# A change to a kernel

A Trainium2 kernel in raw Bass. Each change is traced through the code before it is run; then its result is given, and at the end why.

## The inputs

From the reference program:

~~~python
kernel_name = 'mk_adaln_attn_ffn_d1_seqx_r4_1d57a6'
~~~

The reference program's inputs, by name, type and shape:

~~~text
x: float32 [32, 64, 1024]
cond_128: float32 [32, 128]
fside_S_0: float32 [64]
L0_cond_W0: float32 [128, 128]
L0_cond_b0: float32 [128]
L0_cond_W1: float32 [128, 128]
L0_cond_b1: float32 [128]
L0_cond_W2: float32 [128, 8]
L0_cond_b2: float32 [8]
L0_cond_weight: float32 [8, 64, 64, 1]
L0_cond_bias_k: float32 [8, 64]
L0_attn_Wqkv: float32 [1024, 1088]
L0_attn_Wo: float32 [1024, 1024]
L0_cond2_weight: float32 [64, 16, 9]
L0_cond2_c_weight: float32 [64, 128]
L0_ffn_weight: float32 [1024, 1024]
L0_ffn_lora_A: float32 [8, 1024, 16]
L0_ffn_lora_B: float32 [8, 16, 1024]
L0_ffn_gw1: float32 [32, 1024]
L0_ffn_gb1: float32 [32]
L0_ffn_ln_gamma: float32 [32]
L0_ffn_ln_beta: float32 [32]
L0_ffn_gw2: float32 [8, 32]
L0_ffn_gb2: float32 [8]
~~~

## The kernel

This version passes the check below. Parts that the changes do not touch are left out, as marked.

~~~python
from contextlib import ExitStack
import numpy as np
import concourse.bass as bass
from concourse import mybir
F32 = mybir.dt.float32
F32R = mybir.dt.float32r
ALU = mybir.AluOpType
ACT = mybir.ActivationFunctionType
AX = mybir.AxisListType
P = 128
BS, CH, L = 32, 64, 1024
PAIRS = BS // 2
KC = L // P
NH, HD = 32, 32
QKV = NH * HD + 2 * HD
EX = 8
R = 16
GH = 4 * EX
LG = EX * R + GH
TAPS, PH = 9, 4
LP = L // PH
N_TOK = BS * CH
CAPACITY = int(3.0 * N_TOK / EX)
HALF = 1024
NEG = -1e30
N_COND = 10
COND_ATT = 4
COND_ROWS = 8
COND_AGG = 5
GATE_VAR = 7
GATE_GAP = 24
GATE_STEPS = 29
def wait_past(eng, semaphore, value):
    if not isinstance(value, int) or value > 0:
        eng.wait_ge(semaphore, value)
def build(nc, xt, xp, emb_t, c_w0, c_b0, c_w1, c_b1, c_w2, c_b2, c_w, c_bk, wq, wkv, wo, tab, ident_d,
          conv_w, cw_t, fside, ffn_w, lg_w, lora_b, gate_c, out):
    agg_d = nc.dram_tensor("agg_d", (BS, CH, CH), F32, kind="Internal").ap()
    aggb_d = nc.dram_tensor("aggb_d", (PAIRS, P), F32, kind="Internal").ap()
    ctxb_d = nc.dram_tensor("ctxb_d", (PAIRS, P), F32, kind="Internal").ap()
    x1_d = nc.dram_tensor("x1_d", (PAIRS, P, L), F32, kind="Internal").ap()
    ctx = ExitStack()
    with ctx:
        def sb(name, shape, dt=F32, stack=ctx):
            return stack.enter_context(nc.sbuf_tensor(name, shape, dt))
        def sem(name):
            return ctx.enter_context(nc.semaphore(name))
        w_hi = sb("w_hi", [P, KC, L], F32R)
        w_lo = sb("w_lo", [P, KC, L], F32R)
        stage = sb("stage", [P, 2, L])
        ident = sb("ident", [P, P])
        wc = sb("wc", [P, 2, 3, P])
        a_mem = ExitStack()
        early = ExitStack()
        cw_sb = sb("cw_sb", [EX, CH * CH], F32, early)
        agg_sb = sb("agg_sb", [BS, CH * CH], F32, early)
        early.close()
        wo_hi = sb("wo_hi", [P, KC, L], F32R, a_mem)
        wo_lo = sb("wo_lo", [P, KC, L], F32R, a_mem)
        x_hi = sb("x_hi", [P, KC, P], F32R, a_mem)
        x_lo = sb("x_lo", [P, KC, P], F32R, a_mem)
        tab_sb = sb("tab_sb", [P, NH, CH], F32, a_mem)
        sc = sb("sc", [P, NH, CH], F32, a_mem)
        pt = sb("pt", [P, NH // 2, P], F32, a_mem)
        qt = sb("qt", [P, KC, P], F32, a_mem)
        xt_sb = sb("xt_sb", [P, KC, P], F32, a_mem)
        y = sb("y", [P, L], F32, a_mem)
        wkv_sb = sb("wkv_sb", [P, KC, 2 * HD], F32, a_mem)
        bdk = sb("bdk", [P, 2, 4, CH], F32, a_mem)
        bdagg = sb("bdagg", [P, 2, 2, CH], F32, a_mem)
        bdv = sb("bdv", [P, 2, 2 * HD], F32, a_mem)
        aggb = sb("aggb", [P, P], F32, a_mem)
        yk4 = sb("yk4", [P, 4, HD], F32, a_mem)
        yv = sb("yv", [P, HD], F32, a_mem)
        ones = sb("ones", [P, P], F32, a_mem)
        cs_q = sb("cs_q", [P, KC + 1], F32, a_mem)
# ... lines 77 to 92 left out
        early = ExitStack()
        wsum = sb("wsum", [P, QKV], F32, early)
        wsumk4 = sb("wsumk4", [P, 4, HD], F32, early)
        emb_sb = sb("emb_sb", [P, BS], F32, early)
        cwt_sb = sb("cwt_sb", [P, CH], F32, early)
        w0_sb = sb("w0_sb", [P, P], F32, early)
        w1_sb = sb("w1_sb", [P, P], F32, early)
        early.close()
        at_hi = sb("at_hi", [P, KC, P], F32R, a_mem)
        at_lo = sb("at_lo", [P, KC, P], F32R, a_mem)
        xres = sb("xres", [P, L], F32, a_mem)
        a_mem.close()
        acc = sb("acc", [P, PAIRS, L])
        x4 = sb("x4", [P, 4, LP + 2])
        ctxb = sb("ctxb", [P, P])
        cv = sb("cv", [P, 2, KC, P])
        cv_hi = sb("cv_hi", [P, 2, KC, P], F32R)
        cv_lo = sb("cv_lo", [P, 2, KC, P], F32R)
        lgw = sb("lgw", [P, KC, LG])
        x1r = sb("x1r", [P, L])
        tmp_a = sb("tmp_a", [P, PAIRS, EX * R])
        gc = sb("gc", [P, 3 * GH + EX * GH + 2 * EX])
        g_in = sb("g_in", [P, GH])
# ... lines 116 to 129 left out
        tmpw = sb("tmpw", [P, 2, EX * R])
        tt_sb = sb("tt_sb", [P, 2, P])
        rows3 = "p a b -> p (a b)"
        places = [stage[:, 0, :], stage[:, 1, :], sc[:, 0:16, :].rearrange(rows3), sc[:, 16:32, :].rearrange(rows3),
                  pt[:, 0:8, :].rearrange(rows3), pt[:, 8:16, :].rearrange(rows3), xres[:],
                  xt_sb[:].rearrange(rows3), y[:]]
        PLACE = [0, 1, 2, 3, 4, 5, 0, 1] + [6, 0, 1, 6, 0, 1, 6, 0] + [1, 0, 7, 8, 1, 0, 7, 8]
        def before_in_place(n):
            return max((m for m in range(n) if PLACE[m] == PLACE[n]), default=None)
        def landed(eng, n):
            eng.wait_ge(ld_stage[PLACE[n]], 16 * (PLACE[:n + 1].count(PLACE[n])))
        slot = [ctx.enter_context(nc.psum_tensor(f"slot{i}", [P, HALF], F32)) for i in range(3)]
        bank6 = ctx.enter_context(nc.psum_tensor("bank6", [P, 512], F32))
        bank7 = ctx.enter_context(nc.psum_tensor("bank7", [P, 512], F32))
        ld_cond, ld_const, ld_late = sem("ld_cond"), sem("ld_const"), sem("ld_late")
        ld_wkv = sem("ld_wkv")
# ... lines 146 to 149 left out
        agg_act, agg_dve = sem("agg_act"), sem("agg_dve")
        w_hi_done, w_lo_done, w_sum_done = sem("w_hi_done"), sem("w_lo_done"), sem("w_sum_done")
        wsum_kv, cs_psum, cs_ready = sem("wsum_kv"), sem("cs_psum"), sem("cs_ready")
        x_hi_ready, x_lo_ready, y_psum, y_ready = sem("x_hi_ready"), sem("x_lo_ready"), sem("y_psum"), sem("y_ready")
        qt_psum, qt_ready, vv_psum = sem("qt_psum"), sem("qt_ready"), sem("vv_psum")
        aggb_picked, bdv_ready = sem("aggb_picked"), sem("bdv_ready")
        score_psum, score_ready, max_ready = sem("score_psum"), sem("score_ready"), sem("max_ready")
        shifted, exp_ready, sum_ready = sem("shifted"), sem("exp_ready"), sem("sum_ready")
        rsum_ready, prob_ready, pt_psum, pt_ready = sem("rsum_ready"), sem("prob_ready"), sem("pt_psum"), sem("pt_ready")
        at_psum, at_hi_ready, at_lo_ready = sem("at_psum"), sem("at_hi_ready"), sem("at_lo_ready")
        wo_psum, x1_ready = sem("wo_psum"), sem("x1_ready")
        ld_b, ld_x4, ld_ctx, ld_x1r, st_out = sem("ld_b"), sem("ld_x4"), sem("ld_ctx"), sem("ld_x1r"), sem("st_out")
        pads_zero, conv_psum, cv_ready = sem("pads_zero"), sem("conv_psum"), sem("cv_ready")
        cv_hi_ready, cv_lo_ready, lg_psum, lg_ready = sem("cv_hi_ready"), sem("cv_lo_ready"), sem("lg_psum"), sem("lg_ready")
        main_psum, acc_ready = sem("main_psum"), sem("acc_ready")
# ... lines 165 to 167 left out
        LAST = PAIRS - 1
        flat = "p a b -> p (a b)"
        block = ctx.enter_context(nc.Block())
        @block.sync
        def _(sp):
            sp.dma_start(xt_sb[:], xt[0]).then_inc(ld_xt, 16)
            conds = ((emb_sb[:], emb_t), (w0_sb[:], c_w0), (b01_sb[:, 0:1], c_b0), (w1_sb[:], c_w1),
                     (b01_sb[:, 1:2], c_b1), (w2_sb[:], c_w2), (b2_sb[:], c_b2), (bk_sb[:], c_bk),
                     (cwt_sb[:], cw_t), (fs_sb[:], fside))
            assert len(conds) == N_COND
            for t, s in conds:
                sp.dma_start(t, s).then_inc(ld_cond, 16)
            sp.dma_start(ident[:], ident_d).then_inc(ld_const, 16)
            sp.dma_start(cw_sb[:], c_w).then_inc(ld_const, 16)
            def stage_in(n, src):
                m = before_in_place(n)
                if m is not None:
                    sp.wait_ge(w_hi_done, m + 1)
                    sp.wait_ge(w_lo_done, m + 1)
                    if m < KC:
                        sp.wait_ge(w_sum_done, m + 1)
                sp.dma_start(places[PLACE[n]], src).then_inc(ld_stage[PLACE[n]], 16)
            for c in range(KC):
                stage_in(c, wq[c])
            sp.dma_start(wkv_sb[:], wkv).then_inc(ld_wkv, 16)
            sp.wait_ge(agg_act, 2)
            sp.wait_ge(agg_dve, 2)
            sp.dma_start(agg_d.rearrange("b i o -> b (i o)"), agg_sb[:]).then_inc(st_rows, 16)
# ... lines 196 to 200 left out
            def load_agg(n):
                for b in range(2):
                    for r in range(2):
                        sp.dma_start(bdagg[CH * b:CH * b + CH, b, r, :], agg_d[2 * n + b]).then_inc(ld_agg, 16)
                sp.dma_start(aggb[:], aggb_d[n].partition_broadcast(P)).then_inc(ld_aggb, 16)
            load_agg(0)
            for c in range(3):
                stage_in(KC + c, wo[c])
            sp.dma_start(tab_sb[:], tab).then_inc(ld_late, 16)
            sp.dma_start(wc[:], conv_w).then_inc(ld_late, 16)
            def next_x(n):
                sp.wait_ge(y_psum, n)
                sp.dma_start(xt_sb[:], xt[n]).then_inc(ld_xt, 16)
            def next_agg(n):
                sp.wait_ge(vv_psum, n)
                sp.wait_ge(qt_ready, n)
                load_agg(n)
            def residual(n):
                wait_past(sp, st_x1, 16 * n)
                sp.dma_start(xres[:], xp[n]).then_inc(ld_xres, 16)
            def store_x1(n):
                sp.wait_ge(x1_ready, n + 1)
                sp.dma_start(x1_d[n], xres[:]).then_inc(st_x1, 16)
# ... lines 224 to 230 left out
            def a_loads(i):
                next_agg(i + 1)
                residual(i - 1)
                next_x(i + 2)
                store_x1(i - 1)
# ... lines 236 to 238 left out
            next_agg(LAST)
            residual(LAST - 2)
            for c in range(4):
                if c == 2:
                    sp.wait_ge(y_psum, PAIRS)
                if c == 3:
                    sp.wait_ge(qt_psum, PAIRS)
                stage_in(2 * KC + c, ffn_w[c])
            store_x1(LAST - 2)
            residual(LAST - 1)
            def load_x4(n):
                for ph in range(PH):
                    sp.dma_start(x4[32 * ph:32 * ph + 32, :, 1:LP + 1],
                                 x1_d[n][:, LP * ph:LP * ph + LP].rearrange("(g c) l -> c g l", g=4)
                                 ).then_inc(ld_x4, 16)
            def load_ctx(n):
                sp.dma_start(ctxb[:], ctxb_d[n].partition_broadcast(P)).then_inc(ld_ctx, 16)
            sp.wait_ge(pads_zero, 1)
            load_x4(0)
            load_ctx(0)
            for c in range(4, KC):
                stage_in(2 * KC + c, ffn_w[c])
            store_x1(LAST - 1)
            residual(LAST)
            sp.wait_ge(conv_psum, 1)
            sp.dma_start(lgw[:], lg_w).then_inc(ld_b, 16)
            sp.dma_start(gc[:], gate_c).then_inc(ld_b, 16)
            sp.dma_start(x1r[:], x1_d[0]).then_inc(ld_x1r, 16)
            sp.wait_ge(st_x1, 32)
            load_x4(1)
            sp.wait_ge(cv_ready, 1)
            load_ctx(1)
            store_x1(LAST)
            sp.wait_ge(st_x1, 16 * PAIRS)
            sp.dma_start(lb_sb[:], lora_b).then_inc(ld_b, 16)
            def b_next(n):
                sp.wait_ge(conv_psum, n)
                load_x4(n)
                sp.wait_ge(cv_ready, n)
                load_ctx(n)
            def b_residual(n):
                sp.wait_ge(acc_ready, n)
                sp.dma_start(x1r[:], x1_d[n]).then_inc(ld_x1r, 16)
            with sp.Fori(1, LAST) as i:
                b_next(i + 1)
                b_residual(i)
            b_residual(LAST)
            with sp.Fori(0, PAIRS) as i:
                sp.wait_ge(out_ready, i + 1)
                sp.dma_start(out[i], acc[:, bass.ds(i, 1), :].rearrange("p a n -> p (a n)")).then_inc(st_out, 16)
            sp.wait_ge(st_out, 16 * PAIRS)
        @block.tensor
        def _(pe):
            def split_product(dst, a_hi, a_lo, b_hi, b_lo, before=lambda c: None):
                for c in range(KC):
                    before(c)
                    for t, (a, b) in enumerate(((a_hi, b_hi), (a_hi, b_lo), (a_lo, b_hi))):
                        for k in range(2):
                            m = pe.matmul(dst[:, 512 * k:512 * k + 512], a(c), b[:, c, 512 * k:512 * k + 512],
                                          start=(c == 0 and t == 0), stop=(c == KC - 1 and t == 2))
                return m
            pe.wait_ge(ld_cond, 16 * N_COND)
            pe.matmul(bank7[:, 0:BS], w0_sb[:], emb_sb[:], start=True, stop=True).then_inc(cond_pe, 1)
            pe.wait_ge(cond_act, 1)
            pe.matmul(bank7[:, BS:2 * BS], w1_sb[:], h_sb[:, 0, :], start=True, stop=True).then_inc(cond_pe, 1)
# ... lines 304 to 322 left out
            def products(n, before=lambda c: None):
                pe.wait_ge(x_hi_ready, n + 1)
                pe.wait_ge(x_lo_ready, n + 1)
                split_product(slot[2], lambda c: x_hi[:, c, :], lambda c: x_lo[:, c, :], w_hi, w_lo, before)
                for c in range(KC):
                    m = pe.matmul(bank6[:, 0:2 * HD], xt_sb[:, c, :], wkv_sb[:, c, :],
                                  start=(c == 0), stop=(c == KC - 1))
                m.then_inc(y_psum, 1)
            def mix_q(n):
                pe.wait_ge(y_ready, n + 1)
                pe.wait_ge(ld_agg, 64 * (n + 1))
                for c in range(KC):
                    pe.matmul(slot[2][:, P * c:P * c + P].rearrange("p (b o) -> p b o", b=2),
                              y[:, P * c:P * c + P], bdagg[:, :, 0, :], start=True, stop=True)
                pe.matmul(bank6[:, P:2 * P].rearrange("p (b o) -> p b o", b=2), yk4[:, :, :].rearrange(flat),
                          bdagg[:, :, 0, :], start=True, stop=True).then_inc(qt_psum, 1)
            def mix_v(n):
                for b in range(2):
                    m = pe.matmul(bank7[:, HD * b:HD * b + HD], bdagg[:, b, :, :].rearrange(flat), yv[:],
                                  start=True, stop=True)
                m.then_inc(vv_psum, 1)
# ... lines 344 to 359 left out
            def attend(i):
                pe.wait_ge(pt_ready, 2 * i + 2)
                pe.wait_ge(bdv_ready, i + 1)
                for b in range(2):
                    for eo in range(2):
                        m = pe.matmul(slot[2][CH * eo:CH * eo + CH, 512 * b:512 * b + 512]
                                      .rearrange("p (c t) -> p c t", c=KC), bdv[:, b, :],
                                      pt[:, eo::2, CH * b:CH * b + CH], start=True, stop=True)
                m.then_inc(at_psum, 1)
            def project(n):
                pe.wait_ge(at_hi_ready, n + 1)
                pe.wait_ge(at_lo_ready, n + 1)
                split_product(slot[1], lambda c: at_hi[:, c, :], lambda c: at_lo[:, c, :], wo_hi, wo_lo
                              ).then_inc(wo_psum, 1)
            def chunk_split(c):
                pe.wait_ge(w_hi_done, c + 1)
                pe.wait_ge(w_lo_done, c + 1)
            pe.wait_ge(agg_act, 2)
            pe.wait_ge(ld_wkv, 16)
            products(0, chunk_split)
            pe.wait_ge(wsum_kv, 2)
            pe.wait_ge(w_sum_done, KC)
# ... lines 382 to 415 left out
            pe.wait_ge(at_lo_ready, LAST)
            attend(LAST)
            def conv(n):
                pe.wait_ge(ld_x4, 64 * (n + 1))
                for g in range(4):
                    for j in range(2):
                        for s in range(3):
                            m = pe.matmul(slot[0][:, 512 * j:512 * j + 512].rearrange("p (a t) -> p a t", a=PH)
                                          [:, :, 32 * g:32 * g + 32],
                                          x4[:, g, P * j + s:P * j + s + P], wc[:, g % 2, s, :],
                                          start=(s == 0), stop=(s == 2))
                m.then_inc(conv_psum, 1)
            def gate_and_lora(n, u):
                pe.wait_ge(cv_ready, n + 1)
                wait_past(pe, lg_ready, n)
                for c in range(KC):
                    m = pe.matmul(bank6[:, 0:LG], cv[:, u, c, :], lgw[:, c, :], start=(c == 0), stop=(c == KC - 1))
                m.then_inc(lg_psum, 1)
            def dense(n, u):
                pe.wait_ge(cv_hi_ready, n + 1)
                pe.wait_ge(cv_lo_ready, n + 1)
                wait_past(pe, acc_ready, n)
                split_product(slot[1], lambda c: cv_hi[:, u, c, :], lambda c: cv_lo[:, u, c, :], w_hi, w_lo
                              ).then_inc(main_psum, 1)
            pe.wait_ge(ld_late, 32)
            conv(0)
            project(LAST)
            chunk_split(3 * KC - 1)
            pe.wait_ge(ld_b, 32)
            def two_pairs(i):
                for u in range(2):
                    pe.wait_ge(cv_ready, 2 * i + u + 1)
                    conv(2 * i + u + 1)
                    gate_and_lora(2 * i + u, u)
                    dense(2 * i + u, u)
# ... lines 451 to 484 left out
        def _(act):
            act.wait_ge(ld_xt, 16)
            act.activation(x_hi[:], xt_sb[:], ACT.Copy).then_inc(x_hi_ready, 1)
            act.wait_ge(ld_cond, 16 * N_COND)
            for t in range(2):
# ... lines 490 to 493 left out
            act.activation(att[:], att[:], ACT.Exp, bias=att_s[:, 0:1], accum_out=att_s[:, 1:2]).then_inc(cond_act, 1)
            def split_hi(n, dst, c):
                landed(act, n)
                act.activation(dst[:, c, :], places[PLACE[n]], ACT.Copy).then_inc(w_hi_done, 1)
            def x_high(n):
                act.wait_ge(ld_xt, 16 * (n + 1))
                act.activation(x_hi[:], xt_sb[:], ACT.Copy).then_inc(x_hi_ready, 1)
            def y_copy(n):
                act.wait_ge(y_psum, n + 1)
                act.activation(y[:], slot[2][:], ACT.Copy)
                act.activation(yk4[:], bank6[:, 0:HD].unsqueeze(1).to_broadcast([P, 4, HD]), ACT.Copy)
                act.activation(yv[:], bank6[:, HD:2 * HD], ACT.Copy).then_inc(y_ready, 1)
            def exps(i):
                for hh in range(2):
                    act.wait_ge(shifted, 2 * i + hh + 1)
                    half = sc[:, 16 * hh:16 * hh + 16, :]
                    act.activation(half, half, ACT.Exp).then_inc(exp_ready, 1)
            def pt_copy(i):
                for hh in range(2):
                    act.wait_ge(pt_psum, 2 * i + hh + 1)
                    act.activation(pt[:, 8 * hh:8 * hh + 8, :], slot[hh][:].rearrange("p (h t) -> p h t", h=8),
                                   ACT.Copy).then_inc(pt_ready, 1)
            def at_high(i):
                act.wait_ge(at_psum, i + 1)
                act.activation(at_hi[:, :, :].rearrange("p c (b t) -> p b c t", b=2),
                               slot[2][:].rearrange("p (b c t) -> p b c t", b=2, c=KC), ACT.Copy
                               ).then_inc(at_hi_ready, 1)
            for c in range(2):
                split_hi(c, w_hi, c)
            for g in (0, 2):
                act.wait_ge(cond_pe, COND_AGG + g + 1)
                act.activation(agg_sb[:, HALF * g:HALF * g + HALF], slot[g % 3][0:BS, :], ACT.Copy
                               ).then_inc(agg_act, 1)
            for c in range(2, KC):
                split_hi(c, w_hi, c)
            y_copy(0)
            x_high(1)
            exps(0)
# ... lines 532 to 538 left out
            def pair(i):
                exps(i)
                y_copy(i + 1)
                pt_copy(i)
                x_high(i + 2)
                at_high(i)
# ... lines 545 to 547 left out
            y_copy(LAST)
            pt_copy(LAST - 1)
            for c in range(4):
                split_hi(2 * KC + c, w_hi, c)
            at_high(LAST - 1)
            exps(LAST)
            for c in range(4, KC):
                split_hi(2 * KC + c, w_hi, c)
            pt_copy(LAST)
            at_high(LAST)
            def conv_high(n, u):
                act.wait_ge(cv_ready, n + 1)
                act.activation(cv_hi[:, u, :, :], cv[:, u, :, :], ACT.Copy).then_inc(cv_hi_ready, 1)
            def lg_copy(n):
                act.wait_ge(lg_psum, n + 1)
                wait_past(act, gate_dve, GATE_STEPS * n)
                act.activation(tmp_a[:, bass.ds(n, 1), :], bank6[:, 0:EX * R].unsqueeze(1), ACT.Copy)
                act.activation(g_in[:], bank6[:, EX * R:LG], ACT.Copy).then_inc(lg_ready, 1)
            def gate_parts(n):
                act.wait_ge(gate_dve, GATE_STEPS * n + GATE_VAR)
                act.activation(g_s[:, 2:3], g_s[:, 1:2], ACT.Sqrt).then_inc(gate_act, 1)
                act.wait_ge(gate_dve, GATE_STEPS * n + GATE_GAP)
                act.activation(g_s[:, 5:6], g_s[:, 4:5], ACT.Exp).then_inc(gate_act, 1)
# ... lines 571 to 587 left out
            def turned_copy(i):
                for u in range(2):
                    act.wait_ge(tt_psum, 2 * i + u + 1)
                    wait_past(act, lb_psum, 2 * i)
                    act.activation(tt_sb[:, u, :], turned[u][:, 0:P], ACT.Copy).then_inc(tt_ready, 1)
# ... lines 593 to 599 left out
            def x_low(n):
                pool.wait_ge(x_hi_ready, n + 1)
                pool.tensor_tensor(x_lo[:], xt_sb[:], x_hi[:].bitcast(F32), ALU.subtract).then_inc(x_lo_ready, 1)
# ... lines 603 to 628 left out
            def conv_low(n, u):
                pool.wait_ge(cv_hi_ready, n + 1)
                pool.tensor_tensor(cv_lo[:, u, :, :], cv[:, u, :, :], cv_hi[:, u, :, :].bitcast(F32), ALU.subtract
                                   ).then_inc(cv_lo_ready, 1)
# ... lines 633 to 637 left out
            def weigh(n, u):
                pool.tensor_tensor(tmpw[:, u, :].rearrange("p (a e r) -> p a e r", a=1, r=R),
                                   tmp_a[:, bass.ds(n, 1), :].rearrange("p a (e r) -> p a e r", r=R),
                                   wmix[:, bass.ds(n, 1), :].unsqueeze(3).to_broadcast([P, 1, EX, R]), ALU.mult
                                   ).then_inc(tmpw_ready, 1)
# ... lines 643 to 649 left out
        def _(dve):
            def cond(ins, value):
                ins.then_inc(cond_dve, 1)
                dve.wait_ge(cond_dve, value)
# ... lines 654 to 662 left out
            dve.wait_ge(cond_pe, COND_AGG)
            dve.tensor_copy(rows[:, 0, :], bank7[0:BS, 192:192 + CH]).then_inc(cond_dve, 1)
            dve.tensor_copy(rows[:, 1, :], bank7[0:BS, 320:320 + CH]).then_inc(cond_dve, 1)
            dve.tensor_copy(aggb_c[:], bank7[:, 256:256 + BS]).then_inc(cond_dve, 1)
            def split_lo(n, dst_hi, dst_lo, c):
                dve.wait_ge(w_hi_done, n + 1)
                dve.tensor_tensor(dst_lo[:, c, :], places[PLACE[n]], dst_hi[:, c, :].bitcast(F32), ALU.subtract
                                  ).then_inc(w_lo_done, 1)
            split_lo(0, w_hi, w_lo, 0)
            split_lo(1, w_hi, w_lo, 1)
            for g in (1, 3):
                dve.wait_ge(cond_pe, COND_AGG + g + 1)
                dve.tensor_copy(agg_sb[:, HALF * g:HALF * g + HALF], slot[g % 3][0:BS, :]).then_inc(agg_dve, 1)
            for c in range(2, KC):
                split_lo(c, w_hi, w_lo, c)
            dve.wait_ge(ld_wkv, 16)
            dve.tensor_reduce(wsum[:, L:QKV], wkv_sb[:].rearrange("p c n -> p n c"), AX.X, ALU.add).then_inc(wsum_kv, 1)
            dve.wait_ge(wsum_kv, 1)
            dve.tensor_copy(wsumk4[:], wsum[:, L:L + HD].unsqueeze(1).to_broadcast([P, 4, HD])).then_inc(wsum_kv, 1)
            dve.wait_ge(cs_psum, 1)
            dve.tensor_copy(cs_q[:], bank7[:, 128:128 + KC + 1]).then_inc(cs_ready, 1)
            dve.tensor_copy(cs_v[:], bank7[:, 160:160 + HD]).then_inc(cs_ready, 1)
            dve.wait_ge(cs_ready, 2)
            def mixed_q(n):
                dve.wait_ge(qt_psum, n + 1)
                dve.wait_ge(ld_aggb, 16 * (n + 1))
                for c in range(KC):
                    dve.scalar_tensor_tensor(out=qt[:, c, :], in0=aggb[:], scalar=cs_q[:, c:c + 1],
                                             in1=slot[2][:, P * c:P * c + P], op0=ALU.mult, op1=ALU.add)
                for j in range(4):
                    q = slice(32 * j, 32 * j + 32)
                    last = dve.scalar_tensor_tensor(
                        out=bdk[q, :, j, :], in0=aggb[q, :].rearrange("p (b k) -> p b k", b=2),
                        scalar=cs_q[q, KC:KC + 1], in1=bank6[q, P:2 * P].rearrange("p (b k) -> p b k", b=2),
                        op0=ALU.mult, op1=ALU.add)
                last.then_inc(qt_ready, 1)
            def mixed_v(n):
                dve.wait_ge(vv_psum, n + 1)
                dve.tensor_copy(aggb_p[:], aggb_c[:, bass.ds(2 * n, 2)]).then_inc(aggb_picked, 1)
                dve.wait_ge(aggb_picked, n + 1)
                for b in range(2):
                    for r in range(2):
                        q = slice(CH * r, CH * r + CH)
                        last = dve.scalar_tensor_tensor(
                            out=bdv[q, b, HD * r:HD * r + HD], in0=cs_v[q, :], scalar=aggb_p[q, b:b + 1],
                            in1=bank7[q, HD * b:HD * b + HD], op0=ALU.mult, op1=ALU.add)
                last.then_inc(bdv_ready, 1)
            dve.wait_ge(zeroed, 4)
            dve.wait_ge(cond_dve, COND_ROWS)
            dve.wait_ge(ld_late, 32)
            mixed_q(0)
            mixed_v(0)
            def softmax_parts(i):
                for hh in range(2):
                    half = sc[:, 16 * hh:16 * hh + 16, :]
                    dve.wait_ge(score_psum, 2 * i + hh + 1)
                    dve.scalar_tensor_tensor(out=half, in0=slot[hh][:].rearrange("p (h k) -> p h k", h=16),
                                             scalar=HD ** -0.5, in1=tab_sb[:, 16 * hh:16 * hh + 16, :],
                                             op0=ALU.mult, op1=ALU.add).then_inc(score_ready, 1)
                    dve.wait_ge(score_ready, 2 * i + hh + 1)
                    dve.tensor_reduce(mx[:, 16 * hh:16 * hh + 16], half, AX.X, ALU.max).then_inc(max_ready, 1)
                for hh in range(2):
                    half = sc[:, 16 * hh:16 * hh + 16, :]
                    dve.wait_ge(exp_ready, 2 * i + hh + 1)
                    dve.tensor_reduce(sm[:, 16 * hh:16 * hh + 16], half, AX.X, ALU.add).then_inc(sum_ready, 1)
                    dve.wait_ge(sum_ready, 2 * i + hh + 1)
                    dve.reciprocal(rs[:, 16 * hh:16 * hh + 16], sm[:, 16 * hh:16 * hh + 16]).then_inc(rsum_ready, 1)
            def residual(n):
                dve.wait_ge(wo_psum, n + 1)
                dve.wait_ge(ld_xres, 16 * (n + 1))
                dve.tensor_tensor(xres[:], slot[1][:], xres[:], ALU.add).then_inc(x1_ready, 1)
            def at_low(i):
                dve.wait_ge(at_hi_ready, i + 1)
                split = "p c (b t) -> p b c t"
                dve.tensor_tensor(at_lo[:, :, :].rearrange(split, b=2),
                                  slot[2][:].rearrange("p (b c t) -> p b c t", b=2, c=KC),
                                  at_hi[:, :, :].bitcast(F32).rearrange(split, b=2), ALU.subtract
                                  ).then_inc(at_lo_ready, 1)
# ... lines 741 to 751 left out
                mixed_v(i + 1)
            softmax_parts(LAST - 1)
            mixed_q(LAST)
            dve.memset(x4[:, :, 0:1], 0.0)
            dve.memset(x4[:, :, LP + 1:LP + 2], 0.0).then_inc(pads_zero, 1)
            for c in range(4):
                split_lo(2 * KC + c, w_hi, w_lo, c)
            residual(LAST - 2)
            at_low(LAST - 1)
            mixed_v(LAST)
            softmax_parts(LAST)
            for c in range(4, KC):
                split_lo(2 * KC + c, w_hi, w_lo, c)
            residual(LAST - 1)
            at_low(LAST)
            def conv_sum(n, u):
                dve.wait_ge(conv_psum, n + 1)
                dve.wait_ge(ld_ctx, 16 * (n + 1))
                dve.tensor_tensor(cv[:, u, :, :], slot[0][:].rearrange("p (c t) -> p c t", c=KC),
                                  ctxb[:].unsqueeze(1).to_broadcast([P, KC, P]), ALU.add).then_inc(cv_ready, 1)
            def dense_sum(n):
                dve.wait_ge(main_psum, n + 1)
                dve.wait_ge(ld_x1r, 16 * (n + 1))
                dve.tensor_tensor(acc[:, bass.ds(n, 1), :], slot[1][:].unsqueeze(1), x1r[:].unsqueeze(1), ALU.add
                                  ).then_inc(acc_ready, 1)
# ... lines 777 to 783 left out
                def step(ins):
                    steps[0] += 1
                    ins.then_inc(gate_dve, 1)
                    dve.wait_ge(gate_dve, GATE_STEPS * n + steps[0])
# ... lines 788 to 858 left out
def _phased(a):
    return a.reshape(*a.shape[:-1], LP, PH).swapaxes(-1, -2).reshape(a.shape)
def _layout(i):
# ... lines 862 to 872 left out
    a["c_b2"] = np.tile(i["L0_cond_b2"], (BS, 1))
# ... lines 874 to 882 left out
    a["tab"] = np.concatenate([tab, tab]).astype(np.float32)
    a["ident_d"] = np.eye(P, dtype=np.float32)
    w = i["L0_cond2_weight"]
    cw = np.zeros((PH, 32, 2, 3, PH, 32), np.float32)
    for s in range(3):
        for qi in range(PH):
            for po in range(PH):
                t = 4 * (s - 1) + qi - po + TAPS // 2
                if 0 <= t < TAPS:
                    for g in range(4):
                        at = 16 * (g % 2)
                        cw[qi, at:at + 16, g // 2, s, po, at:at + 16] = w[16 * g:16 * g + 16, :, t].T
    a["conv_w"] = cw.reshape(P, 2, 3, P)
    a["cw_t"] = i["L0_cond2_c_weight"].T
    a["fside"] = i["fside_S_0"].reshape(1, CH)
    def in_rows(m):
        return m.reshape(2, P, PH, -1).transpose(1, 0, 2, 3).reshape(P, KC, -1)
    a["ffn_w"] = in_rows(_phased(i["L0_ffn_weight"].T)).transpose(1, 0, 2)
    lora_a = i["L0_ffn_lora_A"].transpose(1, 0, 2).reshape(L, EX * R)
    a["lg_w"] = in_rows(np.concatenate([lora_a, i["L0_ffn_gw1"].T], 1))
    a["lora_b"] = _phased(i["L0_ffn_lora_B"].reshape(EX * R, L))
    a["gate_c"] = np.tile(np.concatenate([i["L0_ffn_gb1"], i["L0_ffn_ln_gamma"], i["L0_ffn_ln_beta"],
# ... lines 905 to 907 left out
def kernel(**inputs):
# ... lines 909 to 913 left out
    for name, a in host.items():
        arrays[f"in_{name}"] = a
        args[name] = nc.dram_tensor(f"in_{name}", a.shape, mybir.dt.from_np(a.dtype), kind="ExternalInput").ap()
    out = nc.dram_tensor("out_0", (PAIRS, P, L), F32, kind="ExternalOutput").ap()
# ... lines 918 to 921 left out
~~~

## The check

Each version is built for the chip and then run in the instruction-level simulator with its race detector on. The run must end, and the outputs must be finite and agree with the reference within bounds. A version can fail by a data race, a semaphore race, a deadlock, NaN or inf, wrong values, a read of memory that it has not written, or a refusal by the build. The simulator fills memory that was never written with NaN and refuses most reads of bytes that still belong to an earlier tile.

## Change 1, to the kernel above

~~~diff
--- before.py
+++ after.py
@@ -17,8 +17,11 @@
 R = 16
 GH = 4 * EX
 LG = EX * R + GH
-TAPS, PH = 9, 4
+TAPS, PH = 9, 8
 LP = L // PH
+GROUPS = 4
+GC = CH // GROUPS
+Y_CUT = 416
 N_TOK = BS * CH
 CAPACITY = int(3.0 * N_TOK / EX)
 HALF = 1024
@@ -45,11 +48,17 @@
             return stack.enter_context(nc.sbuf_tensor(name, shape, dt))
         def sem(name):
             return ctx.enter_context(nc.semaphore(name))
-        w_hi = sb("w_hi", [P, KC, L], F32R)
-        w_lo = sb("w_lo", [P, KC, L], F32R)
-        stage = sb("stage", [P, 2, L])
+        weights = ExitStack()
+        wq_hi = sb("wq_hi", [P, KC, QKV], F32R, weights)
+        wq_lo = sb("wq_lo", [P, KC, QKV], F32R, weights)
+        weights.close()
+        wd_hi = sb("wd_hi", [P, KC, L], F32R)
+        wd_lo = sb("wd_lo", [P, KC, L], F32R)
+        wc = sb("wc", [P, GROUPS, 2, P])
+        assert 2 * QKV == 2 * L + P
+        stage = sb("stage", [P, L])
+        x8 = sb("x8", [P, 2 * GROUPS, LP + 1])
         ident = sb("ident", [P, P])
-        wc = sb("wc", [P, 2, 3, P])
         a_mem = ExitStack()
         early = ExitStack()
         cw_sb = sb("cw_sb", [EX, CH * CH], F32, early)
@@ -57,6 +66,9 @@
         early.close()
         wo_hi = sb("wo_hi", [P, KC, L], F32R, a_mem)
         wo_lo = sb("wo_lo", [P, KC, L], F32R, a_mem)
+        late = ExitStack()
+        spare = sb("spare", [P, L], F32, late)
+        late.close()
         x_hi = sb("x_hi", [P, KC, P], F32R, a_mem)
         x_lo = sb("x_lo", [P, KC, P], F32R, a_mem)
         tab_sb = sb("tab_sb", [P, NH, CH], F32, a_mem)
@@ -65,7 +77,6 @@
         qt = sb("qt", [P, KC, P], F32, a_mem)
         xt_sb = sb("xt_sb", [P, KC, P], F32, a_mem)
         y = sb("y", [P, L], F32, a_mem)
-        wkv_sb = sb("wkv_sb", [P, KC, 2 * HD], F32, a_mem)
         bdk = sb("bdk", [P, 2, 4, CH], F32, a_mem)
         bdagg = sb("bdagg", [P, 2, 2, CH], F32, a_mem)
         bdv = sb("bdv", [P, 2, 2 * HD], F32, a_mem)
@@ -95,6 +106,7 @@
         wsumk4 = sb("wsumk4", [P, 4, HD], F32, early)
         emb_sb = sb("emb_sb", [P, BS], F32, early)
         cwt_sb = sb("cwt_sb", [P, CH], F32, early)
+        wkv_sb = sb("wkv_sb", [P, KC, 2 * HD], F32, early)
         w0_sb = sb("w0_sb", [P, P], F32, early)
         w1_sb = sb("w1_sb", [P, P], F32, early)
         early.close()
@@ -103,13 +115,12 @@
         xres = sb("xres", [P, L], F32, a_mem)
         a_mem.close()
         acc = sb("acc", [P, PAIRS, L])
-        x4 = sb("x4", [P, 4, LP + 2])
+        x1r = sb("x1r", [P, L])
         ctxb = sb("ctxb", [P, P])
         cv = sb("cv", [P, 2, KC, P])
         cv_hi = sb("cv_hi", [P, 2, KC, P], F32R)
         cv_lo = sb("cv_lo", [P, 2, KC, P], F32R)
         lgw = sb("lgw", [P, KC, LG])
-        x1r = sb("x1r", [P, L])
         tmp_a = sb("tmp_a", [P, PAIRS, EX * R])
         gc = sb("gc", [P, 3 * GH + EX * GH + 2 * EX])
         g_in = sb("g_in", [P, GH])
@@ -130,10 +141,10 @@
         tmpw = sb("tmpw", [P, 2, EX * R])
         tt_sb = sb("tt_sb", [P, 2, P])
         rows3 = "p a b -> p (a b)"
-        places = [stage[:, 0, :], stage[:, 1, :], sc[:, 0:16, :].rearrange(rows3), sc[:, 16:32, :].rearrange(rows3),
+        places = [stage[:], x8[:].rearrange(rows3)[:, 0:L], sc[:, 0:16, :].rearrange(rows3), sc[:, 16:32, :].rearrange(rows3),
                   pt[:, 0:8, :].rearrange(rows3), pt[:, 8:16, :].rearrange(rows3), xres[:],
-                  xt_sb[:].rearrange(rows3), y[:]]
-        PLACE = [0, 1, 2, 3, 4, 5, 0, 1] + [6, 0, 1, 6, 0, 1, 6, 0] + [1, 0, 7, 8, 1, 0, 7, 8]
+                  xt_sb[:].rearrange(rows3), y[:], spare[:]]
+        PLACE = [0, 1, 2, 3, 4, 5, 0, 1] + [6, 0, 1, 6, 0, 1, 6, 0] + [0, 7, 9, 8, 0, 7, 9, 8]
         def before_in_place(n):
             return max((m for m in range(n) if PLACE[m] == PLACE[n]), default=None)
         def landed(eng, n):
@@ -150,6 +161,7 @@
         agg_act, agg_dve = sem("agg_act"), sem("agg_dve")
         w_hi_done, w_lo_done, w_sum_done = sem("w_hi_done"), sem("w_lo_done"), sem("w_sum_done")
         wsum_kv, cs_psum, cs_ready = sem("wsum_kv"), sem("cs_psum"), sem("cs_ready")
+        wkv_hi_done, wkv_lo_done, kv_ready = sem("wkv_hi_done"), sem("wkv_lo_done"), sem("kv_ready")
         x_hi_ready, x_lo_ready, y_psum, y_ready = sem("x_hi_ready"), sem("x_lo_ready"), sem("y_psum"), sem("y_ready")
         qt_psum, qt_ready, vv_psum = sem("qt_psum"), sem("qt_ready"), sem("vv_psum")
         aggb_picked, bdv_ready = sem("aggb_picked"), sem("bdv_ready")
@@ -158,7 +170,7 @@
         rsum_ready, prob_ready, pt_psum, pt_ready = sem("rsum_ready"), sem("prob_ready"), sem("pt_psum"), sem("pt_ready")
         at_psum, at_hi_ready, at_lo_ready = sem("at_psum"), sem("at_hi_ready"), sem("at_lo_ready")
         wo_psum, x1_ready = sem("wo_psum"), sem("x1_ready")
-        ld_b, ld_x4, ld_ctx, ld_x1r, st_out = sem("ld_b"), sem("ld_x4"), sem("ld_ctx"), sem("ld_x1r"), sem("st_out")
+        ld_b, ld_x8, ld_ctx, ld_x1r, st_out = sem("ld_b"), sem("ld_x8"), sem("ld_ctx"), sem("ld_x1r"), sem("st_out")
         pads_zero, conv_psum, cv_ready = sem("pads_zero"), sem("conv_psum"), sem("cv_ready")
         cv_hi_ready, cv_lo_ready, lg_psum, lg_ready = sem("cv_hi_ready"), sem("cv_lo_ready"), sem("lg_psum"), sem("lg_ready")
         main_psum, acc_ready = sem("main_psum"), sem("acc_ready")
@@ -177,6 +189,7 @@
             assert len(conds) == N_COND
             for t, s in conds:
                 sp.dma_start(t, s).then_inc(ld_cond, 16)
+            sp.dma_start(wkv_sb[:], wkv).then_inc(ld_wkv, 16)
             sp.dma_start(ident[:], ident_d).then_inc(ld_const, 16)
             sp.dma_start(cw_sb[:], c_w).then_inc(ld_const, 16)
             def stage_in(n, src):
@@ -189,7 +202,6 @@
                 sp.dma_start(places[PLACE[n]], src).then_inc(ld_stage[PLACE[n]], 16)
             for c in range(KC):
                 stage_in(c, wq[c])
-            sp.dma_start(wkv_sb[:], wkv).then_inc(ld_wkv, 16)
             sp.wait_ge(agg_act, 2)
             sp.wait_ge(agg_dve, 2)
             sp.dma_start(agg_d.rearrange("b i o -> b (i o)"), agg_sb[:]).then_inc(st_rows, 16)
@@ -207,7 +219,6 @@
             for c in range(3):
                 stage_in(KC + c, wo[c])
             sp.dma_start(tab_sb[:], tab).then_inc(ld_late, 16)
-            sp.dma_start(wc[:], conv_w).then_inc(ld_late, 16)
             def next_x(n):
                 sp.wait_ge(y_psum, n)
                 sp.dma_start(xt_sb[:], xt[n]).then_inc(ld_xt, 16)
@@ -239,23 +250,25 @@
             next_agg(LAST)
             residual(LAST - 2)
             for c in range(4):
-                if c == 2:
+                if c == 1:
                     sp.wait_ge(y_psum, PAIRS)
                 if c == 3:
                     sp.wait_ge(qt_psum, PAIRS)
                 stage_in(2 * KC + c, ffn_w[c])
             store_x1(LAST - 2)
             residual(LAST - 1)
-            def load_x4(n):
-                for ph in range(PH):
-                    sp.dma_start(x4[32 * ph:32 * ph + 32, :, 1:LP + 1],
-                                 x1_d[n][:, LP * ph:LP * ph + LP].rearrange("(g c) l -> c g l", g=4)
-                                 ).then_inc(ld_x4, 16)
+            def load_x8(n):
+                for qi in range(PH):
+                    ph, first = (qi + PH // 2) % PH, int(qi < PH // 2)
+                    sp.dma_start(x8[GC * qi:GC * qi + GC, :, first:first + LP],
+                                 x1_d[n][:, LP * ph:LP * ph + LP].rearrange("(g c) l -> c g l", c=GC)
+                                 ).then_inc(ld_x8, 16)
             def load_ctx(n):
                 sp.dma_start(ctxb[:], ctxb_d[n].partition_broadcast(P)).then_inc(ld_ctx, 16)
             sp.wait_ge(pads_zero, 1)
-            load_x4(0)
+            load_x8(0)
             load_ctx(0)
+            sp.dma_start(wc[:], conv_w).then_inc(ld_late, 16)
             for c in range(4, KC):
                 stage_in(2 * KC + c, ffn_w[c])
             store_x1(LAST - 1)
@@ -265,7 +278,7 @@
             sp.dma_start(gc[:], gate_c).then_inc(ld_b, 16)
             sp.dma_start(x1r[:], x1_d[0]).then_inc(ld_x1r, 16)
             sp.wait_ge(st_x1, 32)
-            load_x4(1)
+            load_x8(1)
             sp.wait_ge(cv_ready, 1)
             load_ctx(1)
             store_x1(LAST)
@@ -273,7 +286,7 @@
             sp.dma_start(lb_sb[:], lora_b).then_inc(ld_b, 16)
             def b_next(n):
                 sp.wait_ge(conv_psum, n)
-                load_x4(n)
+                load_x8(n)
                 sp.wait_ge(cv_ready, n)
                 load_ctx(n)
             def b_residual(n):
@@ -293,10 +306,14 @@
                 for c in range(KC):
                     before(c)
                     for t, (a, b) in enumerate(((a_hi, b_hi), (a_hi, b_lo), (a_lo, b_hi))):
-                        for k in range(2):
-                            m = pe.matmul(dst[:, 512 * k:512 * k + 512], a(c), b[:, c, 512 * k:512 * k + 512],
+                        at = 0
+                        for d in dst:
+                            m = pe.matmul(d, a(c), b[:, c, at:at + d.shape[1]],
                                           start=(c == 0 and t == 0), stop=(c == KC - 1 and t == 2))
+                            at += d.shape[1]
                 return m
+            def banks(s):
+                return [slot[s][:, 0:512], slot[s][:, 512:1024]]
             pe.wait_ge(ld_cond, 16 * N_COND)
             pe.matmul(bank7[:, 0:BS], w0_sb[:], emb_sb[:], start=True, stop=True).then_inc(cond_pe, 1)
             pe.wait_ge(cond_act, 1)
@@ -323,18 +340,18 @@
             def products(n, before=lambda c: None):
                 pe.wait_ge(x_hi_ready, n + 1)
                 pe.wait_ge(x_lo_ready, n + 1)
-                split_product(slot[2], lambda c: x_hi[:, c, :], lambda c: x_lo[:, c, :], w_hi, w_lo, before)
-                for c in range(KC):
-                    m = pe.matmul(bank6[:, 0:2 * HD], xt_sb[:, c, :], wkv_sb[:, c, :],
-                                  start=(c == 0), stop=(c == KC - 1))
-                m.then_inc(y_psum, 1)
+                split_product([slot[2][:, 0:Y_CUT], slot[2][:, 512:512 + Y_CUT], bank6[:, 0:QKV - 2 * Y_CUT]],
+                              lambda c: x_hi[:, c, :], lambda c: x_lo[:, c, :], wq_hi, wq_lo, before
+                              ).then_inc(y_psum, 1)
             def mix_q(n):
                 pe.wait_ge(y_ready, n + 1)
                 pe.wait_ge(ld_agg, 64 * (n + 1))
                 for c in range(KC):
+                    if c == 2 * Y_CUT // P:
+                        pe.wait_ge(kv_ready, n + 1)
                     pe.matmul(slot[2][:, P * c:P * c + P].rearrange("p (b o) -> p b o", b=2),
                               y[:, P * c:P * c + P], bdagg[:, :, 0, :], start=True, stop=True)
-                pe.matmul(bank6[:, P:2 * P].rearrange("p (b o) -> p b o", b=2), yk4[:, :, :].rearrange(flat),
+                pe.matmul(bank6[:, 2 * P:3 * P].rearrange("p (b o) -> p b o", b=2), yk4[:, :, :].rearrange(flat),
                           bdagg[:, :, 0, :], start=True, stop=True).then_inc(qt_psum, 1)
             def mix_v(n):
                 for b in range(2):
@@ -369,13 +386,14 @@
             def project(n):
                 pe.wait_ge(at_hi_ready, n + 1)
                 pe.wait_ge(at_lo_ready, n + 1)
-                split_product(slot[1], lambda c: at_hi[:, c, :], lambda c: at_lo[:, c, :], wo_hi, wo_lo
+                split_product(banks(1), lambda c: at_hi[:, c, :], lambda c: at_lo[:, c, :], wo_hi, wo_lo
                               ).then_inc(wo_psum, 1)
             def chunk_split(c):
                 pe.wait_ge(w_hi_done, c + 1)
                 pe.wait_ge(w_lo_done, c + 1)
             pe.wait_ge(agg_act, 2)
-            pe.wait_ge(ld_wkv, 16)
+            pe.wait_ge(wkv_hi_done, 1)
+            pe.wait_ge(wkv_lo_done, 1)
             products(0, chunk_split)
             pe.wait_ge(wsum_kv, 2)
             pe.wait_ge(w_sum_done, KC)
@@ -416,14 +434,10 @@
             pe.wait_ge(at_lo_ready, LAST)
             attend(LAST)
             def conv(n):
-                pe.wait_ge(ld_x4, 64 * (n + 1))
-                for g in range(4):
-                    for j in range(2):
-                        for s in range(3):
-                            m = pe.matmul(slot[0][:, 512 * j:512 * j + 512].rearrange("p (a t) -> p a t", a=PH)
-                                          [:, :, 32 * g:32 * g + 32],
-                                          x4[:, g, P * j + s:P * j + s + P], wc[:, g % 2, s, :],
-                                          start=(s == 0), stop=(s == 2))
+                pe.wait_ge(ld_x8, 16 * PH * (n + 1))
+                for g in range(2 * GROUPS):
+                    for s in range(2):
+                        m = pe.matmul(slot[0][:, P * g:P * g + P], x8[:, g, s:s + LP], wc[:, g % GROUPS, s, :], start=(s == 0), stop=(s == 1))
                 m.then_inc(conv_psum, 1)
             def gate_and_lora(n, u):
                 pe.wait_ge(cv_ready, n + 1)
@@ -435,7 +449,7 @@
                 pe.wait_ge(cv_hi_ready, n + 1)
                 pe.wait_ge(cv_lo_ready, n + 1)
                 wait_past(pe, acc_ready, n)
-                split_product(slot[1], lambda c: cv_hi[:, u, c, :], lambda c: cv_lo[:, u, c, :], w_hi, w_lo
+                split_product(banks(1), lambda c: cv_hi[:, u, c, :], lambda c: cv_lo[:, u, c, :], wd_hi, wd_lo
                               ).then_inc(main_psum, 1)
             pe.wait_ge(ld_late, 32)
             conv(0)
@@ -494,15 +508,19 @@
             act.activation(att[:], att[:], ACT.Exp, bias=att_s[:, 0:1], accum_out=att_s[:, 1:2]).then_inc(cond_act, 1)
             def split_hi(n, dst, c):
                 landed(act, n)
-                act.activation(dst[:, c, :], places[PLACE[n]], ACT.Copy).then_inc(w_hi_done, 1)
+                act.activation(dst[:, c, 0:L], places[PLACE[n]], ACT.Copy).then_inc(w_hi_done, 1)
             def x_high(n):
                 act.wait_ge(ld_xt, 16 * (n + 1))
                 act.activation(x_hi[:], xt_sb[:], ACT.Copy).then_inc(x_hi_ready, 1)
             def y_copy(n):
                 act.wait_ge(y_psum, n + 1)
-                act.activation(y[:], slot[2][:], ACT.Copy)
-                act.activation(yk4[:], bank6[:, 0:HD].unsqueeze(1).to_broadcast([P, 4, HD]), ACT.Copy)
-                act.activation(yv[:], bank6[:, HD:2 * HD], ACT.Copy).then_inc(y_ready, 1)
+                act.activation(y[:, 0:2 * Y_CUT].rearrange("p (k n) -> p k n", k=2),
+                               slot[2][:].rearrange("p (k n) -> p k n", k=2)[:, :, 0:Y_CUT], ACT.Copy
+                               ).then_inc(y_ready, 1)
+                k_at = L - 2 * Y_CUT
+                act.activation(y[:, 2 * Y_CUT:L], bank6[:, 0:k_at], ACT.Copy)
+                act.activation(yk4[:], bank6[:, k_at:k_at + HD].unsqueeze(1).to_broadcast([P, 4, HD]), ACT.Copy)
+                act.activation(yv[:], bank6[:, k_at + HD:k_at + 2 * HD], ACT.Copy).then_inc(kv_ready, 1)
             def exps(i):
                 for hh in range(2):
                     act.wait_ge(shifted, 2 * i + hh + 1)
@@ -518,14 +536,16 @@
                 act.activation(at_hi[:, :, :].rearrange("p c (b t) -> p b c t", b=2),
                                slot[2][:].rearrange("p (b c t) -> p b c t", b=2, c=KC), ACT.Copy
                                ).then_inc(at_hi_ready, 1)
+            act.wait_ge(ld_wkv, 16)
+            act.activation(wq_hi[:, :, L:QKV], wkv_sb[:], ACT.Copy).then_inc(wkv_hi_done, 1)
             for c in range(2):
-                split_hi(c, w_hi, c)
+                split_hi(c, wq_hi, c)
             for g in (0, 2):
                 act.wait_ge(cond_pe, COND_AGG + g + 1)
                 act.activation(agg_sb[:, HALF * g:HALF * g + HALF], slot[g % 3][0:BS, :], ACT.Copy
                                ).then_inc(agg_act, 1)
             for c in range(2, KC):
-                split_hi(c, w_hi, c)
+                split_hi(c, wq_hi, c)
             y_copy(0)
             x_high(1)
             exps(0)
@@ -548,11 +568,11 @@
             y_copy(LAST)
             pt_copy(LAST - 1)
             for c in range(4):
-                split_hi(2 * KC + c, w_hi, c)
+                split_hi(2 * KC + c, wd_hi, c)
             at_high(LAST - 1)
             exps(LAST)
             for c in range(4, KC):
-                split_hi(2 * KC + c, w_hi, c)
+                split_hi(2 * KC + c, wd_hi, c)
             pt_copy(LAST)
             at_high(LAST)
             def conv_high(n, u):
@@ -666,16 +686,18 @@
             dve.tensor_copy(aggb_c[:], bank7[:, 256:256 + BS]).then_inc(cond_dve, 1)
             def split_lo(n, dst_hi, dst_lo, c):
                 dve.wait_ge(w_hi_done, n + 1)
-                dve.tensor_tensor(dst_lo[:, c, :], places[PLACE[n]], dst_hi[:, c, :].bitcast(F32), ALU.subtract
+                dve.tensor_tensor(dst_lo[:, c, 0:L], places[PLACE[n]], dst_hi[:, c, 0:L].bitcast(F32), ALU.subtract
                                   ).then_inc(w_lo_done, 1)
-            split_lo(0, w_hi, w_lo, 0)
-            split_lo(1, w_hi, w_lo, 1)
+            dve.wait_ge(wkv_hi_done, 1)
+            dve.tensor_tensor(wq_lo[:, :, L:QKV], wkv_sb[:], wq_hi[:, :, L:QKV].bitcast(F32), ALU.subtract
+                              ).then_inc(wkv_lo_done, 1)
+            split_lo(0, wq_hi, wq_lo, 0)
+            split_lo(1, wq_hi, wq_lo, 1)
             for g in (1, 3):
                 dve.wait_ge(cond_pe, COND_AGG + g + 1)
                 dve.tensor_copy(agg_sb[:, HALF * g:HALF * g + HALF], slot[g % 3][0:BS, :]).then_inc(agg_dve, 1)
             for c in range(2, KC):
-                split_lo(c, w_hi, w_lo, c)
-            dve.wait_ge(ld_wkv, 16)
+                split_lo(c, wq_hi, wq_lo, c)
             dve.tensor_reduce(wsum[:, L:QKV], wkv_sb[:].rearrange("p c n -> p n c"), AX.X, ALU.add).then_inc(wsum_kv, 1)
             dve.wait_ge(wsum_kv, 1)
             dve.tensor_copy(wsumk4[:], wsum[:, L:L + HD].unsqueeze(1).to_broadcast([P, 4, HD])).then_inc(wsum_kv, 1)
@@ -693,7 +715,7 @@
                     q = slice(32 * j, 32 * j + 32)
                     last = dve.scalar_tensor_tensor(
                         out=bdk[q, :, j, :], in0=aggb[q, :].rearrange("p (b k) -> p b k", b=2),
-                        scalar=cs_q[q, KC:KC + 1], in1=bank6[q, P:2 * P].rearrange("p (b k) -> p b k", b=2),
+                        scalar=cs_q[q, KC:KC + 1], in1=bank6[q, 2 * P:3 * P].rearrange("p (b k) -> p b k", b=2),
                         op0=ALU.mult, op1=ALU.add)
                 last.then_inc(qt_ready, 1)
             def mixed_v(n):
@@ -709,7 +731,7 @@
                 last.then_inc(bdv_ready, 1)
             dve.wait_ge(zeroed, 4)
             dve.wait_ge(cond_dve, COND_ROWS)
-            dve.wait_ge(ld_late, 32)
+            dve.wait_ge(ld_late, 16)
             mixed_q(0)
             mixed_v(0)
             def softmax_parts(i):
@@ -752,23 +774,25 @@
                 mixed_v(i + 1)
             softmax_parts(LAST - 1)
             mixed_q(LAST)
-            dve.memset(x4[:, :, 0:1], 0.0)
-            dve.memset(x4[:, :, LP + 1:LP + 2], 0.0).then_inc(pads_zero, 1)
+            dve.memset(x8[0:CH, :, 0:1], 0.0)
+            dve.memset(x8[CH:P, :, LP:LP + 1], 0.0).then_inc(pads_zero, 1)
             for c in range(4):
-                split_lo(2 * KC + c, w_hi, w_lo, c)
+                split_lo(2 * KC + c, wd_hi, wd_lo, c)
             residual(LAST - 2)
             at_low(LAST - 1)
             mixed_v(LAST)
             softmax_parts(LAST)
             for c in range(4, KC):
-                split_lo(2 * KC + c, w_hi, w_lo, c)
+                split_lo(2 * KC + c, wd_hi, wd_lo, c)
             residual(LAST - 1)
             at_low(LAST)
             def conv_sum(n, u):
                 dve.wait_ge(conv_psum, n + 1)
                 dve.wait_ge(ld_ctx, 16 * (n + 1))
-                dve.tensor_tensor(cv[:, u, :, :], slot[0][:].rearrange("p (c t) -> p c t", c=KC),
-                                  ctxb[:].unsqueeze(1).to_broadcast([P, KC, P]), ALU.add).then_inc(cv_ready, 1)
+                dve.tensor_tensor(cv[:, u, :, :].rearrange("p c (g t) -> p c g t", t=GC),
+                                  slot[0][:].rearrange("p (g c t) -> p c g t", c=PH, t=GC),
+                                  ctxb[:].rearrange("p (c g t) -> p c g t", c=1, t=GC)
+                                  .to_broadcast([P, KC, 2 * GROUPS, GC]), ALU.add).then_inc(cv_ready, 1)
             def dense_sum(n):
                 dve.wait_ge(main_psum, n + 1)
                 dve.wait_ge(ld_x1r, 16 * (n + 1))
@@ -883,20 +907,19 @@
     a["tab"] = np.concatenate([tab, tab]).astype(np.float32)
     a["ident_d"] = np.eye(P, dtype=np.float32)
     w = i["L0_cond2_weight"]
-    cw = np.zeros((PH, 32, 2, 3, PH, 32), np.float32)
-    for s in range(3):
+    cw = np.zeros((PH, GC, GROUPS, 2, PH, GC), np.float32)
+    for s in range(2):
         for qi in range(PH):
             for po in range(PH):
-                t = 4 * (s - 1) + qi - po + TAPS // 2
+                t = PH * s + qi - po
                 if 0 <= t < TAPS:
-                    for g in range(4):
-                        at = 16 * (g % 2)
-                        cw[qi, at:at + 16, g // 2, s, po, at:at + 16] = w[16 * g:16 * g + 16, :, t].T
-    a["conv_w"] = cw.reshape(P, 2, 3, P)
+                    for g in range(GROUPS):
+                        cw[qi, :, g, s, po, :] = w[GC * g:GC * g + GC, :, t].T
+    a["conv_w"] = cw.reshape(P, GROUPS, 2, P)
     a["cw_t"] = i["L0_cond2_c_weight"].T
     a["fside"] = i["fside_S_0"].reshape(1, CH)
     def in_rows(m):
-        return m.reshape(2, P, PH, -1).transpose(1, 0, 2, 3).reshape(P, KC, -1)
+        return m.reshape(LP, PH, -1)
     a["ffn_w"] = in_rows(_phased(i["L0_ffn_weight"].T)).transpose(1, 0, 2)
     lora_a = i["L0_ffn_lora_A"].transpose(1, 0, 2).reshape(L, EX * R)
     a["lg_w"] = in_rows(np.concatenate([lora_a, i["L0_ffn_gw1"].T], 1))
~~~

### Trace

**Step 1. Hunks in order.**
- Constants: PH 4→8, so LP 256→128; GROUPS=4, GC=16, Y_CUT=416; QKV stays 1088.
- Memory: `wq_hi`/`wq_lo` [P,8,1088] are closed, then `wd_hi`, `wd_lo`, `wc` reuse them. `stage` is halved, `x8` [P,8,129] is new, `spare` sits under `x_hi`, `wkv_sb` moves to `early`, and `x1r` takes the place of `x4`.
- `places`/`PLACE`: place 1 is `x8`, place 9 is `spare`, and the last eight entries are [0,7,9,8,0,7,9,8].
- Semaphores: `wkv_hi_done`, `wkv_lo_done`, `kv_ready`; `ld_x4` becomes `ld_x8`.
- SP: wkv load earlier, wc load later, y_psum wait at c==1, `load_x8` with 8 DMAs.
- PE: `split_product` over a list; products over two slot[2] parts and bank6; mix_q into bank6 256:384; new conv.
- ACT/DVE: wkv split, `y_copy` in parts, pads, `conv_sum` regrouping. Host: `cw`, `in_rows`.

**Step 2. Weight overlay.** wq takes 2·8·1088·4 = 69632 bytes. wd takes 65536 and `wc` 4·2·128·4 = 4096, total 69632, as the assert says. Can wd or wc be written while products(15) still reads wq? ACT writes `wd_hi` after `y_copy(LAST)`, which waits y_psum ≥ 16, the last matmul of products(15). DVE's `wd_lo` waits w_hi_done 17 or more, thus the same point. The wc DMA follows `sp.wait_ge(y_psum, PAIRS)` at c==1. All three are closed.

**Step 3. early overlay.** Bytes: wsum 4352, wsumk4 512, emb 128, cwt 256, wkv 2048, w0 512, w1 512 = 8320. at_hi+at_lo is 8192, so `w1_sb`'s last 128 bytes now lie under `xres`. The first write of xres is stage_in(8), place 6. SP has by then waited agg_act 2, which ACT reaches after cond_pe ≥ 8; PE's w1 matmul was its second cond matmul. Ordered. `wkv_sb` lies in at_lo's bytes: its readers are ACT's copy, DVE's subtract and DVE's reduce, and at_low(0) is a later DVE instruction, behind DVE's own `dve.wait_ge(wsum_kv, 1)`, that also follows ACT through wkv_hi_done.

**Step 4. Place 1 and x8.** Place 1 last holds n=13. DVE's split_lo(13), if made by the printed helper, waits w_hi_done 14; the wo calls are in left-out lines. The pads come after mixed_q(15), long after wo is needed. load_x8(0) waits pads_zero. The first 64 partitions get column 0 from memset and 1..128 from DMA; the others get 0..127 and pad 128. Every cell is rewritten, stale weights included.

**Step 5. spare and the late places.** n=16 uses place 0 with m=15, waiting counts 16. n=17 (xt_sb) and n=18 (spare, exactly x_hi's bytes) follow y_psum 16, so products(15) has read x_hi, and its waits covered x_high and x_low's reads of xt_sb. n=19 (y) follows qt_psum 16. n=20..23 have m=16..19.

x1r now covers spare: is split_lo(22) done before the x1r DMA? `store_x1(LAST - 1)` waits x1_ready 15, incremented by residual(14), which the DVE queue places after split_lo(23). That wait precedes the x1r DMA. ACT's reads are covered by w_hi_done 24.

**Step 6. Other B tensors.** Offsets from the a_mem base: x1r 65536–69632, ctxb to 70144, cv to 78336, cv_hi to 86528, cv_lo to 94720, lgw to 99840, tmp_a to 108032, gc to 109504. gc covers part of y (106496–110592), place 8 for n=23; the same x1_ready 15 wait covers it. ctxb covers x_lo, released by y_psum 16. lgw covers pt and qt; conv_psum 1 follows attend(15) on PE. tmp_a covers the end of qt, xt_sb and y, written after lg_psum, hence after scores(15), cv_ready and the splits. Later small tensors are left out; gate work follows gate_and_lora(0), itself after project(15). Space: the base grows 1056, A loses 2048, B loses 4128, so neither peak grows.

**Step 7. products and bank6.** Destinations are 416, 416 and 256 columns, each inside one bank; column offsets 0, 416, 832. Each bank starts at c=0,t=0 only, and no other matmul enters the group. Could mix_q overwrite before ACT has read? y_ready now follows only the slot[2] copy, and mix_q's first matmuls write slot[2]; ACT is then in bank6, another bank. Chunks 0..5 read y below 768 < 832. At c=6 (832//128) PE waits kv_ready, so y[832:1024], yk4, yv and the bank6 reads are complete. yv's user mix_v has no wait of its own and depended on mix_q's wait already. K is bank6 192:224, V 224:256, matching wq columns 1024 and 1056.

Bank6 is now written earlier in products(n+1). mixed_q(n) reads slot[2] first and bank6 after, signalling only once with qt_ready; products writes slot[2] too, so whatever frees slot[2] from that function frees bank6. The exact call order is left out.

**Step 8. Start and deadlock.** SP issues wkv without waits. ACT splits it, DVE follows, PE waits both only after its cond work and agg_act. wkv splits precede the agg copies without needing anything from them. ld_late: DVE waits 16 and only tab can supply it, since wc follows pads_zero, itself after that wait. PE's 32 needs wc, issued after residual(14)'s load; that chain needs residual(13), not conv(0). No cycle.

**Step 9. Convolution.** For qi<4, column lp+s holds position 8(lp+s−1)+qi+4; for qi≥4 it holds 8(lp+s)+qi−4. Both equal 8lp+8s+qi−4. With output 8lp+po and centre 4, t=8s+qi−po, as on the host. Taps 0..8: po=0 gets 0..7 from s=0 and 8 from s=1,qi=0; po=7 gets t=0 at s=0,qi=7 and 1..8 at s=1. Batch group g (0..7) uses weight g%4. Each 128-column group finishes s=0,1 before the next start, so clearing the bank's bits harms nothing, as the Trainium skill's PSUM page states that data stays. Loads: 8·16=128 per pair, wait 128(n+1); each load follows conv_psum n, so counts do not mix.

**Step 10. Layout after conv.** slot[0] is (g, po, t); conv_sum puts cv[p, po, 16g+t], which is row 64b+channel. Three free dimensions per operand, as at_low also uses. Feature is 8p+c, and `in_rows` reshape(LP, PH) gives the same row. `_phased` and x1_d use PH and LP. The unphasing of the output is left out and cannot be checked.

**Step 11. Weighing.** No fault is found. The riskiest new access is the x1r DMA over spare, closed by `sp.wait_ge(x1_ready, n + 1)` in store_x1(LAST - 1); next is the split y_ready/kv_ready pair, closed at c==6. Residual doubt lies in left-out lines. The forecast is a pass.

Verdict before the run: it passes the check (chance of passing: 82 in 100).

### Result

The version passed the check.

## Why change 1 passed

A near version failed with a data race:

~~~text
RaceCondition: Single-core race (core 0)
WRITE(spare) without proper synchronization with prior op WRITE(ctxb) that updates ld_ctx to 16, but this WRITE only waited on ld_ctx >= 0. Both are SDMA packets (numbered per (queue, engine) ring, over the whole run, in the order their producers registered them): prior is packets on HWDGE queue of SP (qSPDynamicHW) engines 0,1,2,3,4,5,6,7,8,9,10,11,12,13,14,15 (#170 on engine 0); current is packets on HWDGE queue of SP (qSPDynamicHW) engines 0,1,2,3,4,5,6,7,8,9,10,11,12,13,14,15 (#174 on engine 0): same ring (engine 0), but no packet from #170 up to (not including) #174 carries DMB or WB, and [cut]
[cut]
~~~

From that version to this one:

~~~diff
--- before.py
+++ after.py
@@ -116,4 +116,5 @@
         a_mem.close()
         acc = sb("acc", [P, PAIRS, L])
+        x1r = sb("x1r", [P, L])
         ctxb = sb("ctxb", [P, P])
         cv = sb("cv", [P, 2, KC, P])
@@ -121,5 +122,4 @@
         cv_lo = sb("cv_lo", [P, 2, KC, P], F32R)
         lgw = sb("lgw", [P, KC, LG])
-        x1r = sb("x1r", [P, L])
         tmp_a = sb("tmp_a", [P, PAIRS, EX * R])
         gc = sb("gc", [P, 3 * GH + EX * GH + 2 * EX])
@@ -438,6 +438,5 @@
                 for g in range(2 * GROUPS):
                     for s in range(2):
-                        m = pe.matmul(slot[0][:].rearrange("p (a t) -> p a t", a=PH)[:, :, GC * g:GC * g + GC],
-                                      x8[:, g, s:s + LP], wc[:, g % GROUPS, s, :], start=(s == 0), stop=(s == 1))
+                        m = pe.matmul(slot[0][:, P * g:P * g + P], x8[:, g, s:s + LP], wc[:, g % GROUPS, s, :], start=(s == 0), stop=(s == 1))
                 m.then_inc(conv_psum, 1)
             def gate_and_lora(n, u):
@@ -791,6 +790,8 @@
                 dve.wait_ge(conv_psum, n + 1)
                 dve.wait_ge(ld_ctx, 16 * (n + 1))
-                dve.tensor_tensor(cv[:, u, :, :], slot[0][:].rearrange("p (c t) -> p c t", c=KC),
-                                  ctxb[:].unsqueeze(1).to_broadcast([P, KC, P]), ALU.add).then_inc(cv_ready, 1)
+                dve.tensor_tensor(cv[:, u, :, :].rearrange("p c (g t) -> p c g t", t=GC),
+                                  slot[0][:].rearrange("p (g c t) -> p c g t", c=PH, t=GC),
+                                  ctxb[:].rearrange("p (c g t) -> p c g t", c=1, t=GC)
+                                  .to_broadcast([P, KC, 2 * GROUPS, GC]), ALU.add).then_inc(cv_ready, 1)
             def dense_sum(n):
                 dve.wait_ge(main_psum, n + 1)
~~~

The easiest place to break is the memory under `spare`. From the `a_mem` base, `wo_hi` and `wo_lo` fill 65536 bytes, as does `acc`, so `spare` and whatever is allocated just after `acc` both start at 65536.

In the near version that tensor was `ctxb`, 512 bytes. SP issues `load_ctx(0)`, the `wc` load, then `stage_in` for n = 20, 21 and 22; n = 22 uses place 9, `spare`. The message names this pair: packets #170 and #174, four apart, match load_ctx(0) and n = 22. SP never waits on `ld_ctx`, hence "only waited on ld_ctx >= 0". Nothing orders the two writes; the Trainium skill's DMA page states that sharing a ring does not.

Here `x1r = sb("x1r", [P, L])` comes first and takes exactly 65536–69632. `ctxb` moves to 69632–70144, inside `x_lo`, which is finished once `y_psum` reaches 16. The first `x1r` load follows `store_x1(LAST - 1)`, which waits `x1_ready` 15. `residual(LAST - 1)` on DVE raises it after `split_lo(2 * KC + c, wd_hi, wd_lo, c)` up to n = 23. Each split waits for ACT's copy, and ACT waits for the load through `landed`. So the `spare` load and both reads are over first.

The deciding rule, that two SP DMAs which write the same bytes need a semaphore chain between them although they share a queue, comes from the message and that page.

On a chip. No chip run of this version is shown, and a pass in the simulator leaves that open.

The trace in hindsight. The forecast was right. Steps 5 and 6 decided it: step 5 found, for `x1r` over `spare`, the `x1_ready` 15 wait behind DVE's last split; step 6 placed `ctxb` at 69632–70144 over `x_lo`, released by `y_psum` 16; a place clear of `spare` is what the near version lacked. The offsets, the 1056-byte growth and the tap arithmetic recount correctly.

Step 7 left the call order of products against `mixed_q`, and step 10 the output unphasing, to unprinted lines. The pass settles both for the simulator.

To carry over. When a staging buffer is laid over memory that a later phase reuses, work out which later tensor gets those bytes and check that its first load comes after the last staged use, by a semaphore wait and not by place in the DMA queue.
